# A change to a kernel

A Trainium2 kernel in Tile. Each change is traced through the code before it is run; then its result is given, and at the end why.

## The inputs

From the reference program:

~~~python
kernel_name = 'mk_conv_attn_hybrid_d4_conv_nhwc256_0fd46f'
~~~

The reference program's inputs, by name, type and shape:

~~~text
x: float32 [4, 32, 32, 256]
L0_conv_ln1_g: float32 [256]
L0_conv_ln1_b: float32 [256]
L0_conv_w_in: float32 [256, 512]
L0_conv_b_in: float32 [512]
L0_conv_conv_w: float32 [3, 3, 1, 512]
L0_conv_conv_b: float32 [512]
L0_conv_w_x: float32 [512, 144]
L0_conv_w_dt: float32 [16, 512]
L0_conv_dt_bias: float32 [512]
L0_conv_A_log: float32 [512, 64]
L0_conv_D_skip: float32 [512]
L0_conv_ln2_g: float32 [512]
L0_conv_ln2_b: float32 [512]
L0_conv_w_out: float32 [512, 256]
L0_conv_b_out: float32 [256]
L1_conv_w1: float32 [1, 1, 256, 128]
L1_conv_b1: float32 [128]
L1_conv_g1: float32 [128]
L1_conv_be1: float32 [128]
L1_conv_m1: float32 [128]
L1_conv_v1: float32 [128]
L1_conv_w2: float32 [3, 3, 4, 128]
L1_conv_b2: float32 [128]
L1_conv_g2: float32 [128]
L1_conv_be2: float32 [128]
L1_conv_m2: float32 [128]
L1_conv_v2: float32 [128]
L1_conv_w3: float32 [1, 1, 128, 256]
L1_conv_b3: float32 [256]
L2_attn_edge_index: int32 [2, 69632]
L2_attn_Wq: float32 [256, 256]
L2_attn_bq: float32 [256]
L2_attn_Wk: float32 [256, 256]
L2_attn_bk: float32 [256]
L2_attn_Wv: float32 [256, 256]
L2_attn_bv: float32 [256]
L2_attn_Wo: float32 [256, 256]
L2_attn_bo: float32 [256]
L2_attn_gamma: float32 [256]
L2_attn_beta: float32 [256]
L2_ffn_router_w: float32 [8, 256]
L2_ffn_w1: float32 [8, 256, 256]
L2_ffn_b1: float32 [8, 256]
L2_ffn_w2: float32 [8, 256, 256]
L2_ffn_b2: float32 [8, 256]
L3_attn_W_in: float32 [256, 1024]
L3_attn_b_in: float32 [1024]
L3_attn_W_conv: float32 [512, 512]
L3_attn_b_conv: float32 [512]
L3_attn_A_log: float32 [512, 16]
L3_attn_W_bc: float32 [512, 32]
L3_attn_b_bc: float32 [32]
L3_attn_W_dt: float32 [512, 512]
L3_attn_b_dt: float32 [512]
L3_attn_W_out: float32 [512, 256]
L3_attn_b_out: float32 [256]
L3_ffn_gate_w: float32 [256, 8]
L3_ffn_gate_b: float32 [8]
L3_ffn_W1: float32 [8, 256, 512]
L3_ffn_b1: float32 [8, 512]
L3_ffn_W2: float32 [8, 512, 256]
L3_ffn_b2: float32 [8, 256]
~~~

## The kernel

This version passes the check below. Parts that the changes do not touch are left out, as marked.

~~~python
from contextlib import ExitStack
import concourse.bass as bass
import concourse.tile as tile
from concourse import mybir
from concourse.masks import make_block_diagonal, make_identity
F32 = mybir.dt.float32
BF16 = mybir.dt.bfloat16
I32 = mybir.dt.int32
AF = mybir.ActivationFunctionType
ALU = mybir.AluOpType
AX = mybir.AxisListType
PSUM = bass.MemoryType.PSUM
DRAM = bass.MemoryType.DRAM
P = 128
NB = 4
L = 1024
TB = L // P
C = 256
DI = 512
DC = DI // P
HEADS, HD = 8, 32
NEXP = 8
NEG = -1.0e30
SCATTERS = ((0, 64), (64, 96), (96, 160), (160, 288), (288, 544))
SCANS = ((0, 0), (0, 1), (3, 0), (0, 2), (3, 1), (0, 3), (3, 2), (3, 3))
STAGES = (
    ("front", 0, None), ("front", 1, None), ("front", 2, None), ("front", 3, None), ("middle", 0, (0, 0)),
    ("middle", 1, (0, 1)), ("middle", 2, (0, 2)), ("middle", 3, (0, 3)), ("last", 0, (3, 0)),
    ("last", 1, (3, 1)), ("last", 2, (3, 2)), ("last", 3, (3, 3)),
# ... lines 30 to 36 stand in the diff
VEC_PACKS = (
    (
        ("L0_conv_ln1_g", 2), ("L0_conv_ln1_b", 2), ("L0_conv_b_in", 4), ("L0_conv_conv_w", 36),
        ("L0_conv_conv_b", 4), ("L0_conv_dt_bias", 4), ("L0_conv_D_skip", 4), ("L0_conv_ln2_g", 4),
# ... lines 41 to 61 left out
def by_columns(per, fixed, of=0):
# ... lines 63 to 66 left out
class Metered:
    COST = {
# ... lines 69 to 82 left out
    def __init__(self, what, clock, name=None):
        self.what, self.clock, self.name = what, clock, name
    def __getattr__(self, key):
        got = getattr(self.what, key)
        if self.name is None:
            return Metered(got, self.clock, key) if key in self.COST else got
        cost = self.COST[self.name].get(key)
# ... lines 90 to 97 left out
class Hybrid:
    def __init__(self, ctx, tc, a, out):
# ... lines 100 to 102 left out
        self.const = const = ctx.enter_context(tc.tile_pool(name="const", bufs=1))
        self.dram = ctx.enter_context(tc.tile_pool(name="dram", bufs=1, space=DRAM))
        self.ident = const.tile([P, P], F32, name="ident")
        make_identity(nc, self.ident)
        self.identb = const.tile([P, P], BF16, name="identb")
        nc.vector.tensor_copy(self.identb, self.ident)
        order = const.tile([P, NEXP], I32, name="order")
        nc.gpsimd.iota(order, pattern=[[-1, NEXP]], base=NEXP, channel_multiplier=0)
        self.order = const.tile([P, NEXP], F32, name="orderf")
        nc.vector.tensor_copy(self.order, order)
        self.eps = {}
        for e in (1e-5, 1e-3):
            self.eps[e] = const.tile([P, 1], F32, name=f"eps{len(self.eps)}")
            nc.vector.memset(self.eps[e], e)
# ... lines 117 to 122 stand in the diff
            shape, dtype, name="_".join(str(k) for k in key)
        )
        return self.mem[key]
    def side_psum(self, pool):
        self.psum, self.turn = pool, 0
    def ps(self, name, shape=(P, 512), dtype=F32):
        self.turn += 1
        tag, bufs = (("s", 2), ("s", 2), ("acc", 1))[self.turn % 3]
        return self.psum.tile(list(shape), dtype, tag=tag, name=name, bufs=bufs)
    def pipe(self, items, *steps, cost=1.0, cut=False):
        items = list(items)
        for tick in range(len(items) + len(steps) - 1):
            for s in reversed(range(len(steps))):
                if 0 <= tick - s < len(items):
                    steps[s](items[tick - s])
                    if cut and s:
                        yield cost
            yield cost if tick < len(items) else 0.5
    def load_vectors(self):
        nc, a = self.nc, self.a
        self.vec = {}
        with self.tc.tile_pool(name="vstage", bufs=1) as sp, self.tc.tile_pool(
            name="vpsum", bufs=1, space=PSUM
        ) as pp:
            for n, pack in enumerate(VEC_PACKS):
                rows = sum(k for _, k in pack)
                stage = sp.tile([rows, P], F32, name=f"vstage{n}")
                r = 0
                for name, k in pack:
                    src = a[name]
                    if name == "L0_conv_conv_w":
                        src = src.rearrange("i j u (k p) -> (i j u k) p", p=P)
                    elif len(src.shape) == 2:
                        src = src.rearrange("e (k p) -> (e k) p", p=P)
                    else:
                        src = src.rearrange("(k p) -> k p", p=P)
# ... lines 159 to 168 left out
    def rows(self, name):
        v = self.const.tile([P, C], F32, name="row_" + name)
        self.nc.sync.dma_start(v, self.a[name].rearrange("(o c) -> o c", o=1).to_broadcast([P, C]))
        return v
    def weight(self, pool, name, chunks, src=None):
        src = self.a[name] if src is None else src
# ... lines 175 to 191 left out
    def log_table(self):
        self.nc.scalar.preload_act_table_set("natural_log_exp_and_others")
    def norm(self, pool, src, n, out, tag):
        nc = self.nc
        mv = pool.tile([P, n, 2], F32, tag=tag + "_mv", name=tag + "_mv")
        def stats(j):
            st = pool.tile([P, 6], F32, tag=tag + "_st", name=tag + "_st", bufs=2)
            nc.vector.bn_stats(st, src[:, j, :])
            nc.vector.bn_aggr(mv[:, j, :], st)
        yield from self.pipe(range(n), stats, cost=0.8)
        r = self.rstd(pool, mv[:, :, 1], 1e-5, n, tag)
        yield 0.8
        b = pool.tile([P, n], F32, tag=tag + "_b", name=tag + "_b")
        nc.vector.scalar_tensor_tensor(b, mv[:, :, 0], -1.0, r, ALU.mult, ALU.mult)
        yield 0.5
        for j in range(n):
            nc.scalar.activation(
                out[:, j, :], src[:, j, :], AF.Identity, bias=b[:, j : j + 1], scale=r[:, j : j + 1]
            )
            if j % 4 == 3:
                yield 0.7
    def turned(self, src, n, dst, gain=None):
        nc = self.nc
        def one(item):
# ... lines 216 to 224 left out
            else:
                nc.scalar.activation(
                    to, ps, AF.Identity, bias=gain[1][:, c : c + 1], scale=gain[0][:, c : c + 1]
                )
        yield from self.pipe([(c, g) for c in range(2) for g in range(n // 4)], one, cost=0.8)
    def add_rows(self, dst, row, n):
        for j in range(0, n, 2):
            self.nc.gpsimd.tensor_tensor(
                dst[:, j : j + 2, :], dst[:, j : j + 2, :],
                row.unsqueeze(1).to_broadcast([P, 2, C]), ALU.add,
            )
            yield 0.6
    def mm(self, ps, w, src, chunks, cols):
        for k in range(chunks):
# ... lines 239 to 245 stand in the diff
        cols = pool.tile([P, units], F32, name="A_" + name)
        flat = self.a[name].rearrange("(u g) n -> u (g n)", g=G)
        for k in range(0, units, P):
            m = min(P, units - k)
            raw = stage.tile([m, P], F32, name=f"Ar{k}_" + name)
            nc.sync.dma_start(raw, flat[k : k + m, :])
            turned = stage.tile([m, P], F32, name=f"At{k}_" + name)
# ... lines 253 to 259 stand in the diff
        spread = pool.tile([3 * 32, 32 // G, P], BF16, name="spread_" + name)
        for s in range(3):
            rows = slice(32 * s, 32 * s + 32)
            nc.vector.tensor_copy(
                spread[rows].rearrange("p i (n g) -> p i n g", g=G),
                self.ident[rows, rows].rearrange("p (i g) -> p i g", g=G).unsqueeze(2)
                .to_broadcast([32, 32 // G, n, G]),
            )
        mine = stage.tile([P, G], F32, name="mine_" + name)
        nc.vector.tensor_reduce(
            mine, self.ident.rearrange("p (n g) -> p g n", g=G), AX.X, ALU.add
        )
        collect = pool.tile([P, 32 // G, 32], F32, name="collect_" + name)
        nc.gpsimd.memset(collect, 0.0)
# ... lines 274 to 279 stand in the diff
        for scan in SCANS:
            G = P // self.states[scan[0]]
            units += [
                (scan, d, c, i, j)
                for d in range(DC) for c in range(2) for i in range(32 // G) for j in range(2)
            ]
        chunks, rows, waiting = {}, {}, []
        state = {}
        self.scan_psum = psum
        y = None
        def chunk(k):
            if k >= len(units):
                return
            scan, d, c, i, j = units[k]
# ... lines 294 to 297 left out
            if d == 0:
                bct = self.mem["bc", *scan]
# ... lines 300 to 314 left out
        def chunks_ahead(k, late=False):
            if not late and k + AHEAD < len(units) and units[k + AHEAD][2:] == (0, 0, 0):
                waiting.append(k + AHEAD)
            while waiting:
                scan, d = units[waiting[0]][:2]
# ... lines 320 to 395 left out
        for k in range(len(units) + 4):
# ... lines 397 to 406 left out
            if k < len(units):
                h = mp.tile([P, L], F32, tag="h", name="h", bufs=5)
                nc.vector.tensor_tensor_scan(h, a, inp, 0.0, ALU.mult, ALU.add)
                nc.gpsimd.tensor_tensor(h, h, Cm, ALU.mult)
# ... lines 411 to 417 left out
    def need(self, scan, d):
        late = False
        while ("parts", *scan, d) not in self.ready:
# ... lines 421 to 427 stand in the diff
    def advance(self):
        if self.stage is None:
            can = [
                x for d in (DC - 1, EARLY) for x in self.todo
                if x[2] is None or (x[2], d) in self.done
# ... lines 433 to 436 left out
            self.stage = getattr(self, can[0][0])(can[0][1])
# ... lines 438 to 440 left out
        cost = next(self.stage, None)
        if cost is None:
            self.stage = None
            return 0.0
        if isinstance(cost, Wait):
            self.wait = tuple(cost)
        return cost
    def run(self):
        self.done, self.ready = set(), set()
        self.todo, self.stage, self.wait = list(STAGES), None, None
        self.alone = False
        nc, tc = self.nc, self.tc
        with tc.tile_pool(name="scan", bufs=1) as mp, tc.tile_pool(
# ... lines 454 to 460 stand in the diff
                if n % 2:
                    next(self.mask_work, None)
                now = clock["vector"]
                for e in clock:
                    clock[e] = max(clock[e], now - LAG)
                for _ in range(TICKS):
                    if max(clock.values()) > clock["vector"] + LEAD or self.advance() is None:
                        break
            while self.advance() is not None:
# ... lines 470 to 476 stand in the diff
            self.keep(("parts", *key, d), [3, P, L], BF16)
# ... lines 478 to 502 stand in the diff
            nc.sync.dma_start(self.mem["dt", *key, d][:, g * 512 : (g + 1) * 512], r)
            X = fp.tile([P, 3, 512], BF16, tag="parts", name="parts", bufs=3)
            rest = tile2("x", 2)
            nc.scalar.copy(X[:, 0, :], x)
# ... lines 507 to 515 stand in the diff
            nc.sync.dma_start(
                self.mem["parts", *key, d][:, :, g * 512 : (g + 1) * 512].rearrange("s p t -> p s t"), X
# ... lines 518 to 531 stand in the diff
                lhsT=vec["L0_conv_ln2_b"][:, d : d + 1].to_broadcast([P, P]),
                rhs=w_out[:, d, :],
                start=(d == 0),
                stop=(d == DC - 1),
            )
        nc.vector.tensor_tensor(self.bout0, self.bout0, ps, ALU.add)
        for d in range(DC):
            nc.vector.tensor_scalar(
                w_out[:, d, :], w_out[:, d, :], vec["L0_conv_ln2_g"][:, d : d + 1], None, ALU.mult
# ... lines 541 to 547 stand in the diff
            )
        nc.vector.tensor_tensor(
            w_out, w_out, ps.unsqueeze(1).to_broadcast([P, DC, C]), ALU.subtract
        )
        nc.sync.dma_start(self.keep(("w_out0",), [P, DC, C]), w_out)
    def front(self, b):
        nc, tc, vec = self.nc, self.tc, self.vec
        R, N = 16, 64
        key = (0, b)
        with tc.tile_pool(name=f"f{b}", bufs=1, side="right") as op:
# ... lines 558 to 561 left out
            with tc.tile_pool(name=f"fa{b}", bufs=1, side="right") as fp:
                if b == 0:
                    x = self.x0
                else:
                    x = fp.tile([P, TB, C], F32, name="x0")
# ... lines 567 to 570 left out
                pads = [fp.tile([P, 34, 34], F32, name=f"pad{i}") for i in range(2)]
                for i in range(2):
# ... lines 573 to 579 stand in the diff
                    d, g, k = item
                    pad = pads[d % 2]
# ... lines 582 to 616 left out
                    if k == 8:
                        nc.scalar.activation(
                            u[:, d, g * 512 : (g + 1) * 512], ps, AF.Gelu_apprx_tanh,
                            bias=vec["L0_conv_conv_b"][:, d : d + 1],
                        )
                        if g == 1:
                            nc.sync.dma_start(self.keep(("u", *key, d), [P, L]), u[:, d, :])
                items = []
                for d in range(DC):
                    items += [(d, -1, 0), (d, -1, 1)]
                    items += [(d, g, k) for g in range(2) for k in range(3)]
                yield from self.pipe(items, inward, cost=2.3)
            with tc.tile_pool(name=f"fb{b}", bufs=1, side="right") as fp:
                dtr = fp.tile([R, 1, L], F32, name="dtr")
                bct = fp.tile([P, L], F32, name="bct")
# ... lines 632 to 650 stand in the diff
        yield Wait((key, d))
        for c in range(2):
            self.nc.sync.dma_start(y[64 * c : 64 * c + 64, d, :], self.mem["y", *key, d, c])
    def back0(self, b, tb):
        nc, tc, vec = self.nc, self.tc, self.vec
        with tc.tile_pool(name=f"k{b}", bufs=1, side="right") as sp:
# ... lines 657 to 659 left out
            w_out = sp.tile([P, DC, C], F32, name="w_out0")
# ... lines 661 to 690 left out
            def stats(j):
                st = sp.tile([P, 6], F32, tag="b0st", name="b0st", bufs=2)
# ... lines 693 to 697 left out
            def project(j):
                got[j] = ps = self.ps("ps_o")
                for d in range(DC):
                    nc.tensor.matmul(
                        ps[:, :C], lhsT=y[:, d, j * P : (j + 1) * P], rhs=w_out[:, d, :],
                        start=(d == 0), stop=(d == DC - 1),
                    )
            def add(j):
                nc.vector.scalar_tensor_tensor(
# ... lines 707 to 725 stand in the diff
                rhs=w2s[:, 3 * g : 3 * g + 3, :].rearrange("c k m -> c (k m)"),
                start=True,
                stop=True,
            )
# ... lines 730 to 736 stand in the diff
        self.scale1, self.shift1 = [], []
        for i in "12":
            sd = st.tile([P, 1], F32, name="sd" + i)
            nc.scalar.activation(sd, vec["L1_conv_v" + i], AF.Sqrt, bias=self.eps[1e-3])
            inv = self.const.tile([P, 1], F32, name="inv" + i)
            nc.vector.reciprocal(inv, sd)
            nc.vector.tensor_tensor(inv, inv, vec["L1_conv_g" + i], ALU.mult)
            s = self.const.tile([P, 1], F32, name="shift" + i)
            nc.vector.tensor_tensor(s, vec["L1_conv_b" + i], vec["L1_conv_m" + i], ALU.subtract)
            nc.vector.scalar_tensor_tensor(s, s, inv, vec["L1_conv_be" + i], ALU.mult, ALU.add)
            self.scale1.append(inv)
            self.shift1.append(s)
    def layer1(self, b, tb):
        nc, tc = self.nc, self.tc
        with tc.tile_pool(name=f"l1{b}", bufs=1, side="right") as fp:
# ... lines 752 to 772 left out
            def conv(item):
# ... lines 774 to 786 left out
                if k == 8:
                    nc.scalar.activation(
                        h2[:, g * 512 : (g + 1) * 512], ps, AF.Relu,
                        bias=self.shift1[1], scale=self.scale1[1],
# ... lines 791 to 799 left out
            def add(j):
                tj = tb[:, 2 * j : 2 * j + 2, :]
                nc.vector.tensor_tensor(tj, got.pop(j), tj, ALU.add)
                nc.scalar.activation(tj, tj, AF.Relu)
            yield from self.pipe(range(TB // 2), up, add, cost=1.0)
    def mask_prepare(self):
        nc, tc = self.nc, self.tc
        edges = self.a["L2_attn_edge_index"]
        ne = edges.shape[1] // P
        full, rest = divmod(ne, P)
        self.mask = self.ctx.enter_context(
            tc.tile_pool(name="maskd", bufs=1, space=DRAM)
# ... lines 812 to 815 left out
        self.more = self.const.tile([1, len(SCATTERS)], I32, name="morei")
        with tc.tile_pool(name="mprep", bufs=1) as mp:
            neg = mp.tile([P, 2048], F32, name="neg")
            nc.gpsimd.memset(neg, NEG)
            ends = mp.tile([P, 2, ne], F32, name="ends")
            raws = []
            for a in range(2):
                raw = mp.tile([P, full + 1, P], I32, tag="raw", name="raw", bufs=2)
                nc.sync.dma_start(
                    raw[:, :full, :],
                    edges[a, : full * P * P].rearrange("(q r p) -> r q p", r=P, p=P),
                )
                nc.sync.dma_start(
# ... lines 829 to 845 stand in the diff
                nc.sync.dma_start(flat[q], neg)
            wrap = mp.tile([P, 2, ne], F32, name="wrap")
            nc.vector.tensor_scalar(wrap, ends, 0.0, float(L), ALU.is_lt, ALU.mult)
            nc.vector.tensor_tensor(ends, ends, wrap, ALU.add)
            ok = mp.tile([P, 2, ne], F32, name="ok")
            nc.vector.tensor_scalar(ok, ends, 0.0, None, ALU.is_ge)
            nc.vector.tensor_scalar(wrap, ends, float(L), None, ALU.is_lt)
            nc.vector.tensor_tensor(ok, ok, wrap, ALU.mult)
            nc.vector.tensor_tensor(ok[:, 0, :], ok[:, 0, :], ok[:, 1, :], ALU.mult)
            nc.vector.tensor_scalar(ends, ends, 0.0, float(L), ALU.max, ALU.min)
            lin = mp.tile([P, ne], F32, name="lin")
            nc.vector.scalar_tensor_tensor(
                lin, ends[:, 1, :], float(L), ends[:, 0, :], ALU.mult, ALU.add
            )
# ... lines 860 to 886 stand in the diff
        def zeros(j):
            nc.gpsimd.indirect_dma_start(
                out=self.mask,
                out_offset=bass.IndirectOffsetOnAxis(ap=self.where[:, j : j + 1], axis=0),
                in_=self.zero,
                in_offset=None,
                bounds_check=L * L - 1,
                oob_is_err=False,
            )
        for i, (first, end) in enumerate(SCATTERS):
            if i == 0:
                for j in range(first, end):
                    zeros(j)
                    yield
                continue
            go = nc.gpsimd.value_load(self.more[:, i : i + 1], min_val=0, max_val=1)
            clock = dict(self.clock)
            for arm in tc.Switch({mybir.EngineType.Pool: go}, 2):
                if arm == 1:
                    for j in range(first, min(end, ne)):
                        zeros(j)
            self.clock.update(clock)
            yield
        nc.gpsimd.dma_start(
            self.keep(("maskT",), [TB, P, L], BF16),
# ... lines 912 to 922 stand in the diff
                start=(k == 0), stop=(k == 1),
            )
        nc.vector.tensor_tensor(self.bo, self.bo, ps, ALU.add)
        self.isq = 1.0 / float(HD) ** 0.5
        self.bq = self.const.tile([P, 2], F32, name="bq_")
        nc.vector.tensor_scalar(self.bq, vec["L2_attn_bq"], self.isq, None, ALU.mult)
        byhead = st.tile([P, 4], F32, name="byhead4")
        nc.vector.tensor_reduce(
            byhead, self.ident.rearrange("p (h d) -> p h d", d=HD), AX.X, ALU.add
        )
        self.byhead = self.const.tile([P, 4, 8], F32, name="byhead")
        nc.vector.tensor_copy(self.byhead, byhead.unsqueeze(2).to_broadcast([P, 4, 8]))
        self.onesb = self.const.tile([P, P], BF16, name="onesb")
        nc.vector.memset(self.onesb, 1.0)
        self.ones = self.const.tile([P, 32], F32, name="ones32")
        nc.vector.memset(self.ones, 1.0)
    def attention(self, b, tb):
        nc, tc, vec = self.nc, self.tc, self.vec
        with tc.tile_pool(name=f"at{b}", bufs=1, side="right") as op:
# ... lines 942 to 950 left out
            with tc.tile_pool(name=f"aa{b}", bufs=1, side="right") as fp:
# ... lines 952 to 955 left out
                def project(item):
                    w, dst, bias, sc, c, g = item
                    ps = self.ps("ps_qk")
                    cols = slice(g * 512, (g + 1) * 512)
                    self.mm(ps, lambda k: w[:, k, c * P : (c + 1) * P], xT, 2, cols)
                    nc.scalar.activation(
                        dst[:, c, cols], ps, AF.Identity, bias=bias[:, c : c + 1], scale=sc
                    )
# ... lines 964 to 988 left out
            with tc.tile_pool(name=f"ab{b}", bufs=1, side="right") as fp:
                yield from self.shift(fp, qT, kT, mT, maskT, large)
            with tc.tile_pool(name=f"ac{b}", bufs=1, side="right") as fp:
# ... lines 992 to 1001 left out
            raw, sums = (fp.tile([P, 2, 512], F32, tag=t, name=t, bufs=2) for t in ("raw", "sums"))
# ... lines 1003 to 1023 left out
        top = fp.tile([P, 2], F32, name="top2")
# ... lines 1025 to 1039 left out
        ps = self.ps("ps_n3", (P, 2, 64))
# ... lines 1041 to 1051 left out
        go = {
            E.PE: nc.tensor, E.DVE: nc.vector, E.Activation: nc.scalar, E.SP: nc.sync,
        }
        go = {e: eng.value_load(large, min_val=0, max_val=1) for e, eng in go.items()}
        clock = dict(self.clock)
        for arm in tc.Switch(go, 2):
# ... lines 1058 to 1067 left out
        got = {}
# ... lines 1069 to 1086 left out
        def largest(item):
            nb, hp, g = item
            two = got.pop(item)
            for i in range(2):
                h = 2 * hp + i
                nc.vector.tensor_reduce(mx[:, nb, h, g : g + 1], two[i], AX.X, ALU.max)
# ... lines 1093 to 1097 left out
        nc.vector.tensor_reduce(m, mx, AX.X, ALU.max, negate=True)
# ... lines 1099 to 1113 left out
        yield from self.pipe([(c, g) for c in range(2) for g in range(2)], turn, cost=0.8)
# ... lines 1115 to 1117 left out
        c, at = hp // 2, 64 * (hp % 2)
        alone = self.alone
        acc = self.psum.tile([P, 512], F32, tag="acc", name="ps_at", bufs=1)
        got = {}
# ... lines 1122 to 1164 left out
    def projected(self, fp, nh, att, xa, wo):
        nc = self.nc
        y = fp.tile([P, 4, C], F32, tag="y", name="y_at")
        got = {}
        def project(j):
            got[j] = ps = self.ps("ps_wo", (P, 2, C))
            for i in range(2):
                m = 2 * j + i
                for k in range(2):
                    nc.tensor.matmul(
                        ps[:, i, :], lhsT=att[:, k, m * P : (m + 1) * P], rhs=wo[:, k, :],
                        start=(k == 0), stop=(k == 1),
                    )
        def add(j):
            m = nh * 4 + 2 * j
            nc.vector.tensor_tensor(y[:, 2 * j : 2 * j + 2, :], got.pop(j), xa[:, m : m + 2, :], ALU.add)
        yield from self.pipe(range(2), project, add, cost=1.7)
        return y
    def normed(self, fp, tb, nh, y):
        nc = self.nc
        yield from self.norm(fp, y, 4, y, "lny")
        for j in range(0, 4, 2):
            yj, tj = y[:, j : j + 2, :], tb[:, nh * 4 + j : nh * 4 + j + 2, :]
            nc.gpsimd.tensor_tensor(yj, yj, self.gamma.unsqueeze(1).to_broadcast([P, 2, C]), ALU.mult)
# ... lines 1189 to 1211 stand in the diff
            self.b2[which] = self.const.tile([NEXP, C], F32, name=f"b2{which}")
            nc.sync.dma_start(self.b2[which], a[b2])
        self.gb = self.const.tile([P, NEXP], F32, name="gb")
# ... lines 1215 to 1220 stand in the diff
            (a["L2_ffn_w1"], a["L2_ffn_w2"], self.vec["L2_ffn_b1"], 256) if which == 2
            else (a["L3_ffn_W1"], a["L3_ffn_W2"], self.vec["L3_ffn_b1"], 512)
        )
        KH = hidden // P
        with tc.tile_pool(name=f"m{which}{b}", bufs=1, side="right") as op:
            xT = op.tile([P, 2, L], F32, name="xTm")
            cw = op.tile([P, TB, NEXP], F32, name="cw")
            def expert_weights(e):
                we1 = op.tile([P, 2, hidden], F32, tag="we1", name="we1", bufs=2)
                nc.sync.dma_start(we1, w1[e].rearrange("(k p) n -> p k n", p=P))
                we2 = op.tile([P, KH, C], F32, tag="we2", name="we2", bufs=2)
# ... lines 1232 to 1234 left out
            with tc.tile_pool(name=f"mg{which}{b}", bufs=1, side="right") as gp:
# ... lines 1236 to 1278 left out
                def add(j):
                    tj = tb[:, 2 * j : 2 * j + 2, :]
                    nc.vector.tensor_tensor(tj, got.pop(j), tj, ALU.add)
# ... lines 1282 to 1299 left out
                got[item] = ps = self.ps("ps_e", (P, 2, C))
# ... lines 1301 to 1362 left out
        rest = tile3("r_rest")
# ... lines 1364 to 1374 left out
    def front3(self, b, tb):
        nc, tc, vec = self.nc, self.tc, self.vec
        N = 16
        key = (3, b)
        with tc.tile_pool(name=f"g{b}", bufs=1, side="right") as op:
# ... lines 1380 to 1384 left out
            with tc.tile_pool(name=f"ga{b}", bufs=1, side="right") as fp:
                xm = fp.tile([P, DC, L], F32, name="xm")
                w_cv = self.weight(fp, "L3_attn_W_conv", DC)
                with tc.tile_pool(name=f"gb{b}", bufs=1, side="right") as ip:
# ... lines 1389 to 1423 left out
                    def store(item):
                        d, g = item
                        if g == 0:
                            return
                        nc.sync.dma_start(self.keep(("gate", b, d), [P, L]), got.pop(d))
# ... lines 1429 to 1446 left out
            with tc.tile_pool(name=f"gc{b}", bufs=1, side="right") as fp:
                bct = fp.tile([2 * N, L], F32, name="bct3")
                def low(g):
                    cols = slice(g * 512, (g + 1) * 512)
                    ps = self.ps("ps_x3")
                    self.mm(ps[: 2 * N, :], lambda k: w_bc[:, k, :], u, DC, cols)
                    nc.scalar.activation(bct[:, cols], ps[: 2 * N, :], AF.Identity, bias=bbc)
# ... lines 1454 to 1459 left out
    def back3(self, b, tb):
        nc, tc = self.nc, self.tc
        with tc.tile_pool(name=f"h{b}", bufs=1, side="right") as sp:
# ... lines 1463 to 1468 left out
            def gated(d):
                for g in range(2):
                    cols = slice(g * 512, (g + 1) * 512)
# ... lines 1472 to 1486 left out
            def project(j):
                got[j] = ps = self.ps("ps_o3", (P, 2, C))
                for i in range(2):
                    m = 2 * j + i
                    for d in range(DC):
                        nc.tensor.matmul(
                            ps[:, i, :], lhsT=y[:, d, m * P : (m + 1) * P], rhs=w_out[:, d, :],
                            start=(d == 0), stop=(d == DC - 1),
                        )
            def add(j):
# ... lines 1497 to 1517 stand in the diff
            yield from self.back0(b, tb)
            yield from self.layer1(b, tb)
# ... lines 1520 to 1522 left out
    def last(self, b):
        with self.tc.tile_pool(name=f"e{b}", bufs=1, side="right") as tp:
            tb = tp.tile([P, TB, C], F32, name="tb")
            yield from self.back3(b, tb)
            yield from self.moe(3, b, tb)
            self.nc.sync.dma_start(self.image(self.out, b), tb)
            yield 1.0
def hybrid_kernel(tc, a, out):
# ... lines 1531 to 1537 stand in the diff
    "L0_conv_conv_b", "L0_conv_w_x", "L0_conv_w_dt", "L0_conv_dt_bias", "L0_conv_A_log",
    "L0_conv_D_skip", "L0_conv_ln2_g", "L0_conv_ln2_b", "L0_conv_w_out", "L0_conv_b_out",
    "L1_conv_w1", "L1_conv_b1", "L1_conv_g1", "L1_conv_be1", "L1_conv_m1", "L1_conv_v1",
# ... lines 1541 to 1544 left out
    "L3_attn_W_in", "L3_attn_b_in", "L3_attn_W_conv", "L3_attn_b_conv", "L3_attn_A_log",
    "L3_attn_W_bc", "L3_attn_b_bc", "L3_attn_W_dt", "L3_attn_b_dt", "L3_attn_W_out",
    "L3_attn_b_out", "L3_ffn_gate_w", "L3_ffn_gate_b", "L3_ffn_W1", "L3_ffn_b1", "L3_ffn_W2",
# ... lines 1548 to 1566 left out
~~~

## The check

Each version is built for the chip and then run in the instruction-level simulator with its race detector on. The run must end, and the outputs must be finite and agree with the reference within bounds. A version can fail by a data race, a semaphore race, a deadlock, NaN or inf, wrong values, a read of memory that it has not written, or a refusal by the build. The simulator fills memory that was never written with NaN and refuses most reads of bytes that still belong to an earlier tile. Tile gives a tile its slot at its first write; tiles of one tag take their slots in the order in which the code first writes them, while other ready work may be reordered; a deadlock over slots is found when the kernel is built. The race detector takes semaphore waits and drains, with what follows from them, as order. Queue order serves between TensorE's matmuls and transposes, except in the row-tile case below; on another engine it does not order a compute instruction's write after an earlier compute instruction's read, whatever the distance. It also counts as data races, when nothing orders them, two engines on one PSUM bank and 32-partition quadrant, reads included; two matmuls from different row tiles of one tiling mode into one bank and quadrant; and two Pool instructions in which different Q7 cores both read or both write the same 16 partitions, the cores being counted from each operand's start partition. A wait on an engine's compute instruction covers its earlier compute instructions. Most reads of SBUF or PSUM bytes last written under another tensor's name are refused, padding included.

## Change 1, to the kernel above

~~~diff
--- before.py
+++ after.py
@@ -30,7 +30,7 @@
 )
 EARLY = 1
 SAFE = 40.0
-SORTS = 2
+SCATTERED = 2
 AHEAD = 12
 LATEST = 5
 LEAD, LAG, TICKS = 0.0, 4.0, 2
@@ -117,6 +117,11 @@
         self.x0 = const.tile([P, TB, C], F32, name="x0")
         nc.sync.dma_start(self.x0, self.image(a["x"].rearrange("b h w c -> (b h w) c"), 0))
         self.w_in0 = self.weight(const, "L0_conv_w_in", 2)
+        for _ in self.norm(const, self.x0, TB, self.x0, "ln0"):
+            pass
+        self.blocks = const.tile([P, P], F32, name="blocks")
+        make_block_diagonal(nc, self.blocks, 4)
+        self.states = {0: 64, 3: 16}
         self.mem = {}
     def keep(self, key, shape, dtype=F32):
         self.mem[key] = self.dram.tile(
@@ -239,7 +244,7 @@
             self.nc.tensor.matmul(
                 ps, lhsT=w(k), rhs=src[:, k, cols], start=(k == 0), stop=(k == chunks - 1)
             )
-    def scan_setup(self, stage, psum, name, n):
+    def scan_setup(self, stage, name, n):
         nc, pool = self.nc, self.const
         G = P // n
         units = DI // G
@@ -253,7 +258,7 @@
             nc.vector.tensor_copy(
                 turned.rearrange("u (n g) -> u g n", g=G), raw.rearrange("u (g n) -> u g n", n=n)
             )
-            ps = psum.tile([P, P], F32, tag="pre", name="ps_A")
+            ps = self.early("ps_A")
             nc.tensor.transpose(ps[:, :m], turned, self.ident[:m, :m])
             nc.scalar.activation(cols[:, k : k + m], ps[:, :m], AF.Exp)
         nc.vector.tensor_scalar(cols, cols, -1.0, None, ALU.mult)
@@ -274,6 +279,8 @@
         for i in range(32 // G):
             nc.vector.tensor_copy(collect[:, i, G * i : G * i + G], mine)
         return cols, spread, collect
+    def early(self, name):
+        return self.scan_psum.tile([P, L], F32, tag="x", name=name, bufs=2)
     def scans(self, mp, psum):
         nc = self.nc
         units = []
@@ -421,7 +428,7 @@
             if self.advance() is None:
                 raise RuntimeError(f"{scan} waits for a stage that waits for it")
             late = True
-            for _ in range(0 if self.sorted else SORTS):
+            for _ in range(SCATTERED if self.sorted else 1):
                 next(self.mask_work, None)
         if late:
             self.clock.update(dict.fromkeys(self.clock, max(self.clock.values())))
@@ -454,7 +461,7 @@
             name="scps", bufs=1, space=PSUM
         ) as psum, tc.tile_pool(name="sdps", bufs=1, space=PSUM) as side, tc.manual_schedule():
             self.side_psum(side)
-            self.mask_work, self.sorted = self.mask_prepare(), False
+            self.mask_work, self.sorted = self.setup(), False
             clock = self.clock = dict.fromkeys(Metered.COST, 0.0)
             self.nc = Metered(nc, clock)
             for n, _ in enumerate(self.scans(mp, psum)):
@@ -470,7 +477,7 @@
                 pass
             self.nc = nc
         assert not self.todo
-    def steps(self, fp, key, w, src, chunks, bias, u):
+    def steps(self, fp, key, w, src, chunks, bias, u, between=None):
         nc = self.nc
         for d in range(DC):
             self.keep(("dt", *key, d), [P, L])
@@ -478,25 +485,30 @@
         got = {}
         def tile2(tag, bufs):
             return fp.tile([P, 512], F32, tag="sp_" + tag, name="sp_" + tag, bufs=bufs)
-        def project(item):
+        def linear(item):
             d, g = item
-            got[item] = ps = self.ps("ps_dt")
+            ps = self.ps("ps_dt")
             self.mm(ps, lambda k: w(k, d), src, chunks, slice(g * 512, (g + 1) * 512))
             r, e, l = (tile2(t, n) for t, n in (("r", 3), ("e", 2), ("l", 3)))
             nc.scalar.activation(r, ps, AF.Relu, bias=bias[:, d : d + 1])
             nc.scalar.activation(e, ps, AF.Abs, bias=bias[:, d : d + 1])
-            self.log_table()
+            got[item] = r, e, ps, l
+        def soft(item):
+            _, e, ps, l = got[item]
             nc.scalar.activation(e, e, AF.Exp, scale=-1.0)
             nc.scalar.activation(ps, e, AF.Identity, bias=1.0)
             nc.scalar.activation(l, ps, AF.Ln)
-            got[item] = r, e, ps, l
-        def add(item):
+        def project(item):
+            linear(item)
+            self.log_table()
+            soft(item)
+        def add(item, by=nc.gpsimd):
             d, g = item
             r, e, one, l = got[item]
             nc.vector.scalar_tensor_tensor(e, one, -1.0, e, ALU.add, ALU.subtract)
-            nc.gpsimd.tensor_tensor(l, l, e, ALU.subtract)
-            nc.gpsimd.tensor_tensor(r, l, r, ALU.add)
-            nc.gpsimd.tensor_tensor(l, r, u[:, d, g * 512 : (g + 1) * 512], ALU.mult)
+            by.tensor_tensor(l, l, e, ALU.subtract)
+            by.tensor_tensor(r, l, r, ALU.add)
+            by.tensor_tensor(l, r, u[:, d, g * 512 : (g + 1) * 512], ALU.mult)
         def split(item):
             d, g = item
             r, _, _, x = got[item]
@@ -507,9 +519,9 @@
             nc.vector.tensor_tensor(rest, x, X[:, 0, :], ALU.subtract)
             nc.scalar.copy(X[:, 1, :], rest)
             got[item] = rest, X
-        def low(item):
+        def low(item, by=nc.gpsimd):
             rest, X = got[item]
-            nc.gpsimd.tensor_tensor(X[:, 2, :], rest, X[:, 1, :], ALU.subtract)
+            by.tensor_tensor(X[:, 2, :], rest, X[:, 1, :], ALU.subtract)
         def store(item):
             d, g = item
             _, X = got.pop(item)
@@ -518,14 +530,31 @@
             )
             if g == 1:
                 self.ready.add(("parts", *key, d))
-        yield from self.pipe(
-            [(d, g) for d in range(DC) for g in range(2)], project, add, split, low, store, cost=3.0
-        )
-    def prepare0(self, st, psum):
+        items = [(d, g) for d in range(DC) for g in range(2)]
+        if between is not None:
+            ahead, items = items[:2], items[2:]
+            for item in ahead:
+                linear(item)
+            self.log_table()
+            for item in ahead:
+                soft(item)
+            yield from between
+            for item in ahead:
+                add(item, nc.vector)
+            for item in ahead:
+                split(item)
+            for item in ahead:
+                low(item, nc.vector)
+            for item in ahead:
+                store(item)
+            yield 3.0
+        yield from self.pipe(items, project, add, split, low, store, cost=3.0)
+    def prepare0(self, st):
         nc, vec = self.nc, self.vec
         w_out = self.weight(st, "L0_conv_w_out", DC)
         self.bout0 = self.rows("L0_conv_b_out")
-        ps = psum.tile([P, C], F32, tag="pre", name="ps_b")
+        yield
+        ps = self.ps("ps_b", (P, C))
         for d in range(DC):
             nc.tensor.matmul(
                 ps,
@@ -541,7 +570,7 @@
             )
         mean = st.tile([P, P], F32, name="mean0")
         nc.vector.memset(mean, 1.0 / DI)
-        ps = psum.tile([P, C], F32, tag="pre", name="ps_m")
+        ps = self.ps("ps_m", (P, C))
         for d in range(DC):
             nc.tensor.matmul(
                 ps, lhsT=mean, rhs=w_out[:, d, :], start=(d == 0), stop=(d == DC - 1)
@@ -573,7 +602,8 @@
                     nc.gpsimd.memset(pads[i], 0.0)
                 yield 1.0
                 xT = fp.tile([P, 2, L], F32, name="xT0")
-                yield from self.norm(fp, x, TB, x, "ln1")
+                if b:
+                    yield from self.norm(fp, x, TB, x, "ln1")
                 yield from self.turned(x, TB, xT, (vec["L0_conv_ln1_g"], vec["L0_conv_ln1_b"]))
                 got = {}
                 def inward(item):
@@ -632,19 +662,27 @@
                 def low(item):
                     g, i = item
                     cols = slice(g * 512, (g + 1) * 512)
-                    ps = self.ps("ps_x")
+                    ps = self.ps("ps_x") if i == 0 or b else wide[:, cols]
                     if i == 0:
                         self.mm(ps[:R, :], lambda k: w_x[:, k, :R], u, DC, cols)
                         nc.scalar.copy(dtr[:, 0, cols], ps[:R, :])
                     else:
                         self.mm(ps, lambda k: w_x[:, k, R:], u, DC, cols)
                         nc.scalar.copy(bct[:, cols], ps)
-                yield from self.pipe([(g, i) for g in range(2) for i in range(2)], low, cost=3.4)
-                nc.sync.dma_start(self.keep(("bc", *key), [P, L]), bct)
+                def rows(i):
+                    yield from self.pipe([(g, i) for g in range(2)], low, cost=3.4)
+                    if i:
+                        nc.sync.dma_start(self.keep(("bc", *key), [P, L]), bct)
+                yield from rows(0)
+                wide = None if b else self.early("ps_x")
+                if b:
+                    yield from rows(1)
                 yield from self.steps(
                     fp, key, lambda k, d: w_dt[:, d * P : (d + 1) * P], dtr, 1,
-                    vec["L0_conv_dt_bias"], u,
-                )
+                    vec["L0_conv_dt_bias"], u, None if b else rows(1),
+                )
+        if b == 0:
+            yield from self.prepare()
     def image(self, flat, b):
         return flat[b * L : (b + 1) * L, :].rearrange("(j p) c -> p j c", p=P)
     def scanned(self, key, y, d):
@@ -707,19 +745,18 @@
                     tb[:, j, :], got.pop(j)[:, :C], r[:, j : j + 1], tb[:, j, :], ALU.mult, ALU.add
                 )
             yield from self.pipe(range(TB), project, add, cost=1.7)
-    def prepare1(self, st, psum):
+    def prepare1(self, st):
         nc, vec = self.nc, self.vec
         G, CG = 32, 4
         self.b3 = self.rows("L1_conv_b3")
         w2s = st.tile([CG, 9, P], F32, name="w2s")
         nc.sync.dma_start(w2s, self.a["L1_conv_w2"].rearrange("i j c m -> c (i j) m"))
-        blocks = st.tile([P, P], F32, name="blocks")
-        make_block_diagonal(nc, blocks, CG)
+        yield
         rep = st.tile([CG, G, CG], F32, name="rep")
         nc.vector.tensor_copy(rep, self.ident[:CG, :CG].unsqueeze(1).to_broadcast([CG, G, CG]))
         w2 = st.tile([P, 9, P], F32, name="w2")
         for g in range(3):
-            ps = psum.tile([P, 512], F32, tag="pre5", name="ps_w2")
+            ps = self.ps("ps_w2")
             nc.tensor.matmul(
                 ps[:, : 3 * P],
                 lhsT=rep.rearrange("c g k -> c (g k)"),
@@ -730,7 +767,7 @@
             nc.vector.tensor_tensor(
                 w2[:, 3 * g : 3 * g + 3, :],
                 ps[:, : 3 * P].rearrange("p (k m) -> p k m", m=P),
-                blocks.unsqueeze(1).to_broadcast([P, 3, P]),
+                self.blocks.unsqueeze(1).to_broadcast([P, 3, P]),
                 ALU.mult,
             )
         nc.sync.dma_start(self.keep(("w2",), [P, 9, P]), w2)
@@ -829,17 +866,20 @@
                     raw[:rest, full, :], edges[a, full * P * P :].rearrange("(r p) -> r p", p=P)
                 )
                 raws.append(raw)
-            yield from [None] * 24
-            for a, raw in enumerate(raws):
+            yield from [None] * 8
+            rawfs = []
+            for raw in raws:
                 rawf = mp.tile([P, full + 1, P], F32, tag="rawf", name="rawf", bufs=2)
                 nc.vector.tensor_copy(rawf[:, :full, :], raw[:, :full, :])
                 nc.vector.tensor_copy(rawf[:rest, full, :], raw[:rest, full, :])
-                yield
+                rawfs.append(rawf)
+            yield from [None] * 4
+            for a, rawf in enumerate(rawfs):
+                ps = self.early("ps_e")
                 for q in range(full + 1):
                     m = P if q < full else rest
-                    ps = self.ps("ps_e", (P, P))
-                    nc.tensor.transpose(ps[:, :m], rawf[:m, q, :], self.ident[:m, :m])
-                    nc.vector.tensor_copy(ends[:, a, q * P : q * P + m], ps[:, :m])
+                    nc.tensor.transpose(ps[:, q * P : q * P + m], rawf[:m, q, :], self.ident[:m, :m])
+                nc.vector.tensor_copy(ends[:, a, :], ps[:, :ne])
                 yield
             flat = self.mask.rearrange("(q p f) o -> q p (f o)", q=4, p=P)
             for q in range(4):
@@ -860,27 +900,38 @@
             nc.vector.scalar_tensor_tensor(lin, lin, 1.0, ok[:, 0, :], ALU.add, ALU.mult)
             cnt = mp.tile([P, 1], F32, name="cnt")
             nc.vector.tensor_reduce(cnt, ok[:, 0, :], AX.X, ALU.add)
-            ps = self.ps("ps_c", (P, P))
-            nc.tensor.transpose(ps[:1, :], cnt, self.ident)
+            ps = self.early("ps_c")
+            nc.tensor.transpose(ps[:1, :P], cnt, self.ident)
             top = mp.tile([1, 1], F32, name="top")
-            nc.vector.tensor_reduce(top, ps[:1, :], AX.X, ALU.max)
+            nc.vector.tensor_reduce(top, ps[:1, :P], AX.X, ALU.max)
             more = mp.tile([1, len(SCATTERS)], F32, name="more")
             for i, (first, _) in enumerate(SCATTERS):
                 nc.vector.tensor_scalar(more[:, i : i + 1], top, float(first), None, ALU.is_gt)
             nc.vector.tensor_copy(self.more, more)
             order = mp.tile([P, ne], F32, name="sorted")
-            for r in range(0, ne, 8):
+            few = SCATTERS[0][1]
+            nc.vector.memset(order[:, few:], 0.0)
+            def largest(r):
                 nc.vector.max(out=order[:, r : r + 8], in_=lin)
                 nc.vector.match_replace(
                     out=lin, in_to_replace=order[:, r : r + 8], in_values=lin, imm_value=0.0
                 )
-                yield
+            for r in range(0, few, 8):
+                largest(r)
+            yield
+            go = nc.vector.value_load(self.more[:, 1:2], min_val=0, max_val=1)
+            clock = dict(self.clock)
+            for arm in tc.Switch({mybir.EngineType.DVE: go}, 2):
+                if arm == 1:
+                    for r in range(few, ne, 8):
+                        largest(r)
+            self.clock.update(clock)
+            yield
             nc.vector.tensor_scalar(lin, order, 0.0, 2.0 * L * L, ALU.is_le, ALU.mult)
             nc.vector.scalar_tensor_tensor(lin, order, -1.0, lin, ALU.add, ALU.add)
             nc.vector.tensor_copy(self.where, lin)
         self.sorted = True
         yield
-        yield from self.scatter()
     def scatter(self):
         nc, tc = self.nc, self.tc
         ne = self.where.shape[1]
@@ -912,11 +963,12 @@
             self.mask.rearrange("(j p f) o -> j p (f o)", p=P, j=TB),
         )
         yield
-    def prepare2(self, st, psum):
+    def prepare2(self, st):
         nc, vec = self.nc, self.vec
         self.gamma, self.beta, self.bo = (self.rows("L2_attn_" + n) for n in ("gamma", "beta", "bo"))
         wo = self.weight(st, "L2_attn_Wo", 2)
-        ps = psum.tile([P, C], F32, tag="pre", name="ps_bo")
+        yield
+        ps = self.ps("ps_bo", (P, C))
         for k in range(2):
             nc.tensor.matmul(
                 ps, lhsT=vec["L2_attn_bv"][:, k : k + 1].to_broadcast([P, P]), rhs=wo[:, k, :],
@@ -1189,23 +1241,16 @@
             yield 0.6
             nc.gpsimd.tensor_tensor(tj, tj, yj, ALU.add)
             yield 0.6
-    def prepare_moe(self, st, psum):
+    def prepare_moe(self, st):
         nc, a = self.nc, self.a
-        self.router, self.b2 = {}, {}
+        self.router, self.b2, raws = {}, {}, {}
         for which, router, b2 in (
             (2, "L2_ffn_router_w", "L2_ffn_b2"), (3, "L3_ffn_gate_w", "L3_ffn_b2")
         ):
             wr = self.const.tile([P, 2, NEXP], F32, name=f"wr{which}")
             if a[router].shape[0] == NEXP:
-                raw = st.tile([NEXP, C], F32, name=f"raw{which}")
-                nc.sync.dma_start(raw, a[router])
-                ps = psum.tile([P, C], F32, tag="pre", name="ps_r")
-                for k in range(2):
-                    nc.tensor.transpose(
-                        ps[:, k * NEXP : (k + 1) * NEXP], raw[:, k * P : (k + 1) * P],
-                        self.ident[:NEXP, :NEXP],
-                    )
-                nc.vector.tensor_copy(wr.rearrange("p k e -> p (k e)"), ps[:, : 2 * NEXP])
+                raws[which] = st.tile([NEXP, C], F32, name=f"raw{which}")
+                nc.sync.dma_start(raws[which], a[router])
             else:
                 nc.sync.dma_start(wr, a[router].rearrange("(k p) e -> p k e", p=P))
             self.router[which] = wr
@@ -1215,6 +1260,18 @@
         nc.sync.dma_start(
             self.gb, a["L3_ffn_gate_b"].rearrange("(o e) -> o e", o=1).to_broadcast([P, NEXP])
         )
+        self.bout3 = self.rows("L3_attn_b_out")
+        yield
+        for which, raw in raws.items():
+            ps = self.ps("ps_r", (P, C))
+            for k in range(2):
+                nc.tensor.transpose(
+                    ps[:, k * NEXP : (k + 1) * NEXP], raw[:, k * P : (k + 1) * P],
+                    self.ident[:NEXP, :NEXP],
+                )
+            nc.vector.tensor_copy(
+                self.router[which].rearrange("p k e -> p (k e)"), ps[:, : 2 * NEXP]
+            )
     def moe(self, which, b, tb):
         nc, tc, a = self.nc, self.tc, self.a
         w1, w2, b1, hidden = (
@@ -1497,21 +1554,28 @@
                 tj = tb[:, 2 * j : 2 * j + 2, :]
                 nc.vector.tensor_tensor(tj, got.pop(j), tj, ALU.add)
             yield from self.pipe(range(TB // 2), project, add, cost=3.4)
+    def setup(self):
+        with self.tc.tile_pool(name="prep", bufs=1) as st:
+            yield
+            self.tables = {}
+            for scan, name, n in ((0, "L0_conv_A_log", 64), (3, "L3_attn_A_log", 16)):
+                self.tables[scan] = self.scan_setup(st, name, n)
+                yield
+        yield from self.mask_prepare()
+        yield from self.scatter()
     def prepare(self):
-        nc, tc = self.nc, self.tc
-        with tc.tile_pool(name="prep", bufs=1, side="right") as st, tc.tile_pool(
-            name="preps", bufs=2, space=PSUM
-        ) as psum:
-            self.states = {0: 64, 3: 16}
-            self.tables = {
-                0: self.scan_setup(st, psum, "L0_conv_A_log", 64),
-                3: self.scan_setup(st, psum, "L3_attn_A_log", 16),
-            }
-            self.prepare0(st, psum)
-            self.prepare1(st, psum)
-            self.prepare2(st, psum)
-            self.bout3 = self.rows("L3_attn_b_out")
-            self.prepare_moe(st, psum)
+        with self.tc.tile_pool(name="prepb", bufs=1, side="right") as st:
+            parts = [
+                part(st)
+                for part in (self.prepare0, self.prepare1, self.prepare2, self.prepare_moe)
+            ]
+            for part in parts:
+                next(part)
+                yield 0.5
+            for part in parts:
+                for _ in part:
+                    pass
+                yield 3.0
     def middle(self, b):
         with self.tc.tile_pool(name=f"t{b}", bufs=1, side="right") as tp:
             tb = tp.tile([P, TB, C], F32, name="tb")
@@ -1531,7 +1595,6 @@
     with ExitStack() as ctx:
         k = Hybrid(ctx, tc, a, out)
         k.load_vectors()
-        k.prepare()
         k.run()
 _INS = [
     "x", "L0_conv_ln1_g", "L0_conv_ln1_b", "L0_conv_w_in", "L0_conv_b_in", "L0_conv_conv_w",
~~~

### Trace

1. The hunks in order.
- `SORTS` becomes `SCATTERED`.
- `__init__` normalises `self.x0` in place with const tags `ln0_*`, and builds `self.blocks` and `self.states`.
- `scan_setup` takes its PSUM from the new `early()`: pool `scps`, tag "x", [128, 1024] fp32, `bufs=2`.
- `need` pulls `mask_work` once or twice per advance. `run` starts `self.setup()`.
- `steps` splits into `linear` and `soft`, with an `ahead` path for two items on tag "s"/"acc" PSUM.
- `prepare0/1/2/moe` become generators on `self.ps`.
- `front(0)` skips `norm`, sends the `bct` matmuls to `wide = early("ps_x")`, and ends with `prepare()`.
- `mask_prepare` uses `early` tiles, memsets `order[:, 64:]`, and puts the later sorts in a DVE `Switch`. `scatter` moves to `setup`.
- `setup` opens pool "prep" on the default side. `k.prepare()` leaves `hybrid_kernel`.

2. Is `self.scan_psum` set before the first `early()`? `setup` yields once before any `scan_setup`. `scans` sets `self.scan_psum = psum` before it first reaches `need`, and `mask_work` is only pulled from `need` or after the yields of `scans`. The attribute exists. `self.states`, read at the head of `scans`, now comes from `__init__`.

3. Is `self.tables` complete before scan 0 reads it? The first chunk calls `need`, which loops until `("parts", 0, 0, 0)` is ready and pulls `mask_work` once per advance until the sort is done. Pull 1 opens "prep", pulls 2 and 3 build both tables. `front(0)` yields 8 times in `turned` alone before reaching `steps`, so both tables exist by then. The reading lines (320 to 395) are left out.

4. Can `norm` run in `__init__`? It needs `self.pipe` and `self.rstd`, whose body is left out. `b` and `mv` come from `const`. The Identity activation writes `x0[:, j, :]` after `bn_stats` read it; Tile tracks that through the tile. `front(0)` reads `self.x0` only through `turned`, and `if b:` prevents a second normalisation. Whether `back0` reuses `x0` as residual is not printed; the old code also normalised `x0` in place, so its final contents are unchanged.

5. Does `early` agree with the scans' tag "x"? The shape gives 1024 × 4 = 4096 bytes, two banks, and two slots make four banks. The side pool holds s×2 and acc×1, three banks. That leaves one bank for `y`, 8 in total, if the scans' own tag "x" has that shape; those lines are left out. The removed "preps" pool frees nothing at this time, as it closed before `run`.

6. Do the matmuls into `early` tiles stay in one bank? `wide[:, 0:512]` is bank 0 and `wide[:, 512:1024]` is bank 1, each a four-matmul group with `start` at k = 0. For the edges, `SCATTERS` ends at 544, so ne ≤ 544; with ne = 544, full = 4, rest = 32. Transposes write columns 0, 128, 256, 384 (bank 0) and 512:544 (bank 1). None straddles a bank. The Trainium skill, "PSUM — Partial Sum Buffer", states that several transposes packed into one bank are fine because nothing accumulates. Each starts at partition 0 on one queue. The copy `ps[:, :ne]` reads exactly the written columns on all 128 partitions.

7. Slot order on tag "x" (two slots). The order in code is ps_A ×3 (units = 256 gives two tiles, 64 gives one), then ps_e ×2 near pulls 16 and 17, ps_c at pull 18, and later `wide`. Each of these is written and read to its end within one pull. `wide` is held across one yield; the scans cannot start until parts(0,0,0) is ready, which follows the `bct` copies. At most one other tile is live beside it, so two slots serve.

8. The `ahead` path on `self.ps`. `linear` takes two consecutive turns. The patterns are (s, s), (s, acc) or (acc, s), and each fits two "s" slots and one "acc" slot. Both tiles are held until `add` reads `one`. Does `between` need a third? For b = 0, i = 1, `low` takes `wide[:, cols]`, not `self.ps`; the precedence `(i == 0 or b)` is false there. `mask_prepare` no longer calls `self.ps` either. So no instruction waits for a held slot. SBUF tags: r needs 2 of 3, e 2 of 2, l 2 of 3, parts 2 of 3, `rest` 2 of 2. All fit. The later pipe over six items takes its `e` slots after `add` of the ahead items releases them.

9. Values in the ahead path. Per item the sequence is still Relu, Abs, Exp, Identity into `ps`, Ln, then the `add` chain. `ps` is read by ScalarE, rewritten by ScalarE, then read by VectorE; Tile orders same-bank pairs of two engines. The DVE variants of `add` and `low` take two SBUF inputs from partition 0, which is legal. The `bc` key is kept at the end of `rows(1)`, before `store` marks parts ready, so `self.mem["bc", 0, 0]` exists when `chunk` asks.

10. The mask sort. `few = 64`. `order[:, 64:]` is zeroed on VectorE, and eight `largest` calls fill `order[:, :64]`. `self.more[:, 1]` is `top > 64`, written by `tensor_copy` before `value_load`. If the arm is skipped, zeros give `lin = 2L² − 1`, beyond `bounds_check`, so they are dropped. Valid keys are ≥ 1, so with at most 64 valid edges per partition the first 64 columns hold them all. If the arm is taken, it overwrites columns 64 to ne in steps of 8; the memset and those writes meet through tile `order`. The `Switch` form matches the Pool one in `scatter`; the Trainium skill does not say how a DVE-only arm is ordered against queued work, and the builder code is not printed. No yield falls inside the arm.

11. Pool nesting. "prep" opens on the default side above "scan" and closes at pull 4, before "mprep" opens. "prepb" opens on the right after `f0` has closed and closes before `front(1)`. DRAM pool "maskd" is entered as before.

12. Who writes the prepared tiles before their first read? `prepare()` is part of stage `front(0)`, and `advance` runs one stage at a time, so `bout0`, `w_out0`, `w2`, `scale1`, `bo`, routers and `bout3` precede `middle` and `last`. In `prepare0`, ps_b is read before ps_m is used. `ps_w2` writes and reads `[:, :384]`. `ps_r` writes and reads `[:, :16]`. `blocks` uses group size 4 = CG. The Sqrt activations now fall between Exp users; table loads are placed by the build, and `project` reloads its set. `maskT` is kept earlier than before, since the sort takes about 60 fewer pulls.

13. Weighing. No printed line gives an unordered access, an unwritten read or a slot cycle. The riskiest new access is the pair of `ps_dt` tiles held across `between`; `ps = self.ps("ps_x") if i == 0 or b else wide[:, cols]` closes it. The remaining exposure lies in the unprinted tag "x" definition, `rstd`, and the DVE `Switch`. The forecast is a pass.

Verdict before the run: it passes the check (chance of passing: 71 in 100).

### Result

The version passed the check.

## Why change 1 passed

A near version deadlocked:

~~~text
DeadlockException: Deadlock detected!
Tile ps_e_387 (needed by I-388, InstMatmult from kernel.py::95) is waiting for a slot of tag 'acc' of pool 'sdps' (bufs=1); all of that tag's slots are held by ps_cv_377.
If the tiles on a line above must be live at the same time, raise bufs= for their tag or give some of them another tag.
  line 1627, in kernel: with tile.TileContext(nc) as tc:
~~~

From that version to this one (the hunks that bear on the fault; 11 others are left out):

~~~diff
--- before.py
+++ after.py
@@ -246,5 +245,5 @@
                 ps, lhsT=w(k), rhs=src[:, k, cols], start=(k == 0), stop=(k == chunks - 1)
             )
-    def scan_setup(self, stage, psum, name, n):
+    def scan_setup(self, stage, name, n):
         nc, pool = self.nc, self.const
         G = P // n
@@ -260,5 +259,5 @@
                 turned.rearrange("u (n g) -> u g n", g=G), raw.rearrange("u (g n) -> u g n", n=n)
             )
-            ps = psum.tile([P, P], F32, tag="pre", name="ps_A")
+            ps = self.early("ps_A")
             nc.tensor.transpose(ps[:, :m], turned, self.ident[:m, :m])
             nc.scalar.activation(cols[:, k : k + m], ps[:, :m], AF.Exp)
@@ -281,4 +280,6 @@
             nc.vector.tensor_copy(collect[:, i, G * i : G * i + G], mine)
         return cols, spread, collect
+    def early(self, name):
+        return self.scan_psum.tile([P, L], F32, tag="x", name=name, bufs=2)
     def scans(self, mp, psum):
         nc = self.nc
@@ -461,7 +462,4 @@
         ) as psum, tc.tile_pool(name="sdps", bufs=1, space=PSUM) as side, tc.manual_schedule():
             self.side_psum(side)
-            self.early = SimpleNamespace(
-                tile=lambda shape, dtype, tag, name: self.ps(name, shape, dtype)
-            )
             self.mask_work, self.sorted = self.setup(), False
             clock = self.clock = dict.fromkeys(Metered.COST, 0.0)
@@ -877,9 +876,9 @@
             yield from [None] * 4
             for a, rawf in enumerate(rawfs):
+                ps = self.early("ps_e")
                 for q in range(full + 1):
                     m = P if q < full else rest
-                    ps = self.ps("ps_e", (P, P))
-                    nc.tensor.transpose(ps[:, :m], rawf[:m, q, :], self.ident[:m, :m])
-                    nc.vector.tensor_copy(ends[:, a, q * P : q * P + m], ps[:, :m])
+                    nc.tensor.transpose(ps[:, q * P : q * P + m], rawf[:m, q, :], self.ident[:m, :m])
+                nc.vector.tensor_copy(ends[:, a, :], ps[:, :ne])
                 yield
             flat = self.mask.rearrange("(q p f) o -> q p (f o)", q=4, p=P)
@@ -902,8 +901,8 @@
             cnt = mp.tile([P, 1], F32, name="cnt")
             nc.vector.tensor_reduce(cnt, ok[:, 0, :], AX.X, ALU.add)
-            ps = self.ps("ps_c", (P, P))
-            nc.tensor.transpose(ps[:1, :], cnt, self.ident)
+            ps = self.early("ps_c")
+            nc.tensor.transpose(ps[:1, :P], cnt, self.ident)
             top = mp.tile([1, 1], F32, name="top")
-            nc.vector.tensor_reduce(top, ps[:1, :], AX.X, ALU.max)
+            nc.vector.tensor_reduce(top, ps[:1, :P], AX.X, ALU.max)
             more = mp.tile([1, len(SCATTERS)], F32, name="more")
             for i, (first, _) in enumerate(SCATTERS):
@@ -1265,5 +1264,5 @@
         yield
         for which, raw in raws.items():
-            ps = psum.tile([P, C], F32, tag="pre", name="ps_r")
+            ps = self.ps("ps_r", (P, C))
             for k in range(2):
                 nc.tensor.transpose(
~~~

The weak place is `self.ps`, which hands out tags by a shared counter: `(("s", 2), ("s", 2), ("acc", 1))[self.turn % 3]`, three slots in pool "sdps". `need` pulls `mask_work` after each of its `advance` calls (the original did so too, until the sort ended), so setup and mask work land between the yields of `front(0)`, while a tile of that stage can still be open.

In the near version the edge transposes took `self.ps("ps_e", (P, P))`. The message shows the cost: `ps_e_387` waits for the single "acc" slot, held by `ps_cv_377`. That tile is likely the convolution accumulator of `inward`, open until `if k == 8:`; its allocation is left out. The cycle likely closes on TensorE, with its remaining matmuls queued behind the waiting transpose under `tc.manual_schedule()`. The rule comes from the message: tiles live together need enough `bufs` or another tag. The deadlock was found at build, so no program resulted.

Here `ps = self.early("ps_e")` takes tag "x" of `self.scan_psum`, as do `ps_A` and `ps_c`. Each is written and read within one pull, and none advances `self.turn`. The original kernel also had `self.ps("ps_e", (P, P))`; there, at two pulls per `advance`, `[None] * 24` and the twelve yields of `norm` in `front(0)` likely placed those transposes before `inward`.

`ps = self.ps("ps_x") if i == 0 or b else wide[:, cols]` likewise keeps `rows(1)` off the two held `ps_dt` slots; a failure there is not run.

On a chip. No chip run of this version is shown, and a pass in the simulator leaves that open.

The trace in hindsight. Steps 7 and 8 decided it: the `early` tiles `ps_A`, `ps_e` and `ps_c` finish within one pull, and `mask_prepare` no longer calls `self.ps`. Step 13 ranked the held `ps_dt` pair first; the near run failed on `ps_e` against `ps_cv_377`, a pair the trace did not weigh.

Step 8 is false in "So no instruction waits for a held slot": SBUF slots are reused and waited for; only the two held `ps_dt` slots face no third claim. Step 3 is false in "yields 8 times in `turned` alone": with n = 8 the pipe has 2 × 2 = 4 items and one step, so it yields 4 times, which still covers the three pulls that build the tables.

Steps 3, 4 and 5 rested on left-out lines, step 6 assumed ne = 544, and step 10 left the DVE `Switch` open. The run settles these for the simulator only.

To carry over. When background work is moved so that it interleaves with another stage, check whether it draws PSUM from the same rotating tags while that stage holds a tile across a yield, above all a `bufs=1` tag. Count the tiles live at once per tag against `bufs`.
